# A change to a kernel

A Trainium2 kernel in raw Bass. Each change is traced through the code before it is run; then its result is given, and at the end why.

## The inputs

From the reference program:

~~~python
kernel_name = 'mk_adaln_attn_ffn_d1_seqx_r2_f6b2fd'
~~~

The reference program's inputs, by name, type and shape:

~~~text
x: float32 [8, 512, 512]
itok_B_0_30: int32 [8]
condB_zX: float32 [8]
condB_zY: float32 [8]
condB_zR: float32 [8]
L0_cond_weights: float32 [32, 512, 512]
L0_attn_time_maa_k: float32 [1, 1, 512]
L0_attn_time_maa_v: float32 [1, 1, 512]
L0_attn_time_maa_r: float32 [1, 1, 512]
L0_attn_time_maa_g: float32 [1, 1, 512]
L0_attn_time_decay: float32 [16, 1]
L0_attn_time_faaaa: float32 [16, 1]
L0_attn_Wr: float32 [512, 512]
L0_attn_Wk: float32 [512, 512]
L0_attn_Wv: float32 [512, 512]
L0_attn_Wg: float32 [512, 512]
L0_attn_Wo: float32 [512, 512]
L0_attn_ln_w: float32 [512]
L0_attn_ln_b: float32 [512]
L0_ffn_Wr: float32 [512, 8]
L0_ffn_br: float32 [8]
L0_ffn_W1: float32 [8, 512, 512]
L0_ffn_b1: float32 [8, 512]
L0_ffn_W2: float32 [8, 512, 512]
L0_ffn_b2: float32 [8, 512]
~~~

## The kernel

This version passes the check below. Parts that the changes do not touch are left out, as marked.

~~~python
from contextlib import ExitStack
import numpy as np
import concourse.bass as bass
from concourse import mybir
F32 = mybir.dt.float32
F32R = mybir.dt.float32r
I32 = mybir.dt.int32
ACT = mybir.ActivationFunctionType
ALU = mybir.AluOpType
AX = mybir.AxisListType
P = 128
B, T, D = 8, 512, 512
KT = D // P
H, N = 16, 32
G = P // N
E = 8
CAP = B * T // E
EW = D + 4
META_GATE, META_TOKEN = D, D + 1
TRASH_ROWS = 2 * CAP
# ... lines 21 to 27 stand in the diff
C_EOFF = C_PRI + E
C_TOK = C_EOFF + E
C_TRASH = C_TOK + KT
CW = C_TRASH + 2 * KT
def shape_constants():
# ... lines 33 to 36 left out
    parts = [p == q, p < q, p // N == q // N, np.maximum(q - p - 1, 0), q > p, q + 0 * p,
             P - 1 - p, one * (E - np.arange(E)), one * (CAP * np.arange(E)), B * T + KT * p + r,
             B * T + KT * p + r + 1, B * T + CAP + KT * p + r + 1]
# ... lines 40 to 42 left out
class Step:
    def __init__(self, reg, off):
        self.reg, self.off = reg, off
    def __sub__(self, k):
        return Step(self.reg, self.off - k)
    def __add__(self, k):
        return Step(self.reg, self.off + k)
    def at(self, per, k):
        return self.reg * per + (self.off * per + k)
    def exists(self):
        return not isinstance(self.reg, int) or 0 <= self.reg + self.off < B
    def index(self):
        return self.reg + self.off
def wait(eng, sem, value):
    if isinstance(value, int) and value <= 0:
        return
    eng.wait_ge(sem, value)
def build(nc, x, subj, zxyr, wcond, maa, wproj, wo, decay_heads, decay_rows, bonus, ln_wb, router_w,
# ... lines 61 to 63 left out
    with ctx:
        def sb(name, shape, dt=F32):
            return ctx.enter_context(nc.sbuf_tensor(name, shape, dt))
        def sb_a(name, shape, dt=F32):
            return attention_memory.enter_context(nc.sbuf_tensor(name, shape, dt))
        def sb_e(name, shape, dt=F32):
            return experts_memory.enter_context(nc.sbuf_tensor(name, shape, dt))
        def sem(name):
            return ctx.enter_context(nc.semaphore(name))
# ... lines 73 to 78 left out
        maa_sb = sb("maa_sb", [P, 4, KT])
# ... lines 80 to 85 left out
        zq = sb("zq", [P, 2, B])
        rw_sb = sb("rw_sb", [P, KT, E])
        rb_sb = sb("rb_sb", [P, E])
        subj_sb = sb("subj_sb", [1, B], I32)
# ... lines 90 to 93 left out
        trash = sb("trash", [P, KT])
        slot_i = sb("slot_i", [P, KT], I32)
        b1_sb = sb("b1_sb", [P, E, KT])
# ... lines 97 to 131 stand in the diff
        ht = sb_e("ht", [P, KT, CAP])
        ht_hi = sb_e("ht_hi", [P, KT, CAP], F32R)
        ht_lo = sb_e("ht_lo", [P, KT, CAP], F32R)
        res = sb_e("res", [P, 2, KT, D])
        b2_sb = sb_e("b2_sb", [P, 2, D])
        experts_memory.close()
        bank = [ctx.enter_context(nc.psum_tensor(f"bank{i}", [P, 512], F32)) for i in range(8)]
        LOW, HIGH = bank[:4], bank[4:]
# ... lines 140 to 145 left out
        s_xw = sem("s_xw")
        s_wp = [sem(f"s_wp{i}") for i in range(5)]
# ... lines 148 to 154 left out
        s_cond = sem("s_cond")
# ... lines 156 to 159 left out
        s_log = sem("s_log")
        s_pre = sem("s_pre")
        s_sc = sem("s_sc")
        s_ktr = sem("s_ktr")
        s_kv = sem("s_kv")
# ... lines 165 to 170 stand in the diff
        s_sq = sem("s_sq")
        s_sd = sem("s_sd")
        s_aff = sem("s_aff")
# ... lines 174 to 180 stand in the diff
        s_nrm = sem("s_nrm")
        s_wv = sem("s_wv")
        s_x1 = sem("s_x1")
# ... lines 184 to 188 left out
        s_rbd = sem("s_rbd")
# ... lines 190 to 208 left out
        block = ctx.enter_context(nc.Block())
        N_ZERO = 16 * (E + 2)
        N_TAB = 2 + 2 * H + 3
        n_cst, n_cst2 = 6 * 16, 5 * 16
        def used_wait(eng, b, p, tt):
            if tt < KT - 1:
# ... lines 215 to 220 stand in the diff
            with eng.Fori(0, B - 3) as i:
                body(Step(i, 2))
            for b in range(B - 1, B + 2):
                body(Step(0, b))
        def load_weights(sp, t, e):
            n = t.index() * 2 + e
            sp.dma_start(w_raw[:, e, 0, :, :],
                         w1[bass.ds(n, 1)].rearrange("a (k p) f -> p (a k) f", p=P)).then_inc(s_we[e], 16)
            sp.dma_start(w_raw[:, e, 1, :, :],
                         w2[bass.ds(n, 1)].rearrange("a (k p) f -> p (a k) f", p=P)).then_inc(s_we[e], 16)
        def load_rows(sp, t, e):
            n = t.index() * 2 + e
            sp.dma_start(rows_sb[:, e, :],
                         slots[bass.ds(n * CAP, CAP)].rearrange("(p r) c -> p (r c)", r=KT)).then_inc(s_ein[e], 16)
            sp.dma_start(b2_sb[:, e, :], b2[bass.ds(n, 1)].to_broadcast([P, D])).then_inc(s_ein[e], 16)
        @block.sync
        def _(sp):
# ... lines 238 to 241 left out
            sp.dma_start(bonus_sb[:], bonus.to_broadcast([P, H])).then_inc(s_cst, 16)
            sp.dma_start(maa_sb[:], maa).then_inc(s_cst, 16)
            sp.dma_start(zs[:], zxyr.to_broadcast([P, 3, B])).then_inc(s_cst, 16)
# ... lines 245 to 254 stand in the diff
            sp.dma_start(rb_sb[:], router_b.to_broadcast([P, E])).then_inc(s_cst2, 16)
            sp.dma_start(b1_sb[:], b1).then_inc(s_cst2, 16)
# ... lines 257 to 265 stand in the diff
                    wait(sp, s_lv, (b - 2).at(4, 4))
                    wait(sp, s_lq, (b - 2).at(4, 4))
                    wait(sp, s_store, (b - 2).at(16, 16))
                    sp.dma_start(x1h[:, 1:KT + 1, :],
                                 x[bass.ds((b - 1).index(), 1)].rearrange("a (p r) t -> (a p) r t", r=KT)
                                 ).then_inc(s_resid, 16)
                    sp.wait_ge(s_x1, (b - 1).at(4, 4))
                    sp.dma_start(out[bass.ds((b - 1).index() * T, T)].rearrange("(p r) t -> p r t", r=KT),
                                 x1h[:, 1:KT + 1, :]).then_inc(s_store, 16)
                    for lo, hi in ((1, 113), (113, P)):
                        sp.dma_start(x1h[lo:hi, 0, :], x1h[lo - 1:hi - 1, KT, :]).then_inc(s_halo, 16)
                    for lo, hi in ((0, 112), (112, P - 1)):
# ... lines 278 to 291 stand in the diff
                        load_weights(sp, Step(0, 0), e)
                body(Step(0, b))
            sp.wait_ge(s_scat, 64 * B + N_ZERO)
            for e in range(2):
                load_rows(sp, Step(0, 0), e)
            with sp.Fori(0, E // 2 - 1) as i:
                for e in range(2):
                    sp.wait_ge(s_wlo, Step(i, 0).at(4, 2 * e + 2))
                    load_weights(sp, Step(i, 1), e)
                for e in range(2):
                    sp.wait_ge(s_etr, Step(i, 0).at(8, 4 * e + 4))
                    sp.wait_ge(s_tok, Step(i, 0).at(8, 4 * e + 4))
                    sp.wait_ge(s_b2, Step(i, 0).at(8, 4 * e + 4))
                    load_rows(sp, Step(i, 1), e)
# ... lines 306 to 334 stand in the diff
                        ins.then_inc(s_used, 1)
            def output_product(b):
                pe.wait_ge(s_wp[4], 16)
                pe.wait_ge(s_z, b.at(4, 4))
                for r in range(KT):
                    nxt = b + 1
                    if nxt.exists():
                        pe.wait_ge(s_pev, nxt.at(16, 4 * PR_ + r + 1))
                    else:
# ... lines 344 to 350 stand in the diff
                for k in range(KT):
                    if (b + 2).exists():
                        wait(pe, s_pev, (b + 2).at(16, 4 * PG_ + k + 1))
# ... lines 354 to 359 left out
                    for r in range(KT):
                        last = pe.transpose(HIGH[k][:, r * P:(r + 1) * P], du[:, r, k * P:(k + 1) * P], ident)
                    last.then_inc(s_dtr, 1)
# ... lines 363 to 367 left out
                for k in range(KT):
                    pe.wait_ge(s_dev, b.at(4, k + 1))
                    for r in range(KT):
                        last = pe.matmul(LOW[0][:, r * E:(r + 1) * E], dut[:, k % 2, r * P:(r + 1) * P],
# ... lines 372 to 374 left out
            def prefix(b):
# ... lines 376 to 378 left out
                pe.matmul(LOW[1][:, 0:E], tri, cnt[:], start=True, stop=False, skip_group_check=True)
                pe.matmul(LOW[1][:, E:2 * E], ones[:], cnt[:], start=False, stop=True,
                          skip_group_check=True).then_inc(s_pre, 1)
            def scores(b, c):
                for g in range(KT):
# ... lines 384 to 386 left out
                        pe.wait_ge(s_dev, (b - 2).at(4, g + 1))
                    else:
                        pe.wait_ge(s_pev, b.at(16, 4 * PG_ + g + 1))
# ... lines 390 to 396 stand in the diff
                    wait(pe, s_st, b.at(5, (1, 2)[c - 1]))
                elif (b - 1).exists():
                    pe.wait_ge(s_x1, (b - 1).at(4, 3))
                else:
                    pe.wait_ge(s_pev, b.at(16, 4 * PR_ + 3))
            def k_transpose(b, c):
                bank_of_state(b, c)
                for g in range(KT):
                    last = pe.transpose(LOW[2][:, g * P:(g + 1) * P], kr[:, 0, g, c * P:(c + 1) * P], ident)
                last.then_inc(s_ktr, 1)
            def state_product(b, c):
                pe.wait_ge(s_kdec, b.at(3, c + 1))
                for g in range(KT):
                    last = pe.matmul(LOW[2][:, g * P:(g + 1) * P], kdec[:, g * P:(g + 1) * P],
# ... lines 411 to 421 left out
            def from_state(b, c):
# ... lines 423 to 425 left out
                for g in range(KT):
                    last = pe.matmul(LOW[c % 2][:, g * P:(g + 1) * P], state[:, c % 2, g, :], rdec[:, c % 2, g, :],
                                     start=g == 0, stop=False, skip_group_check=True)
                last.then_inc(s_inter, 1)
            def from_scores(b, c):
                if c == 0:
                    bank_of_y(b, 0)
                for g in range(KT):
                    pe.wait_ge(s_mask, b.at(16, 4 * c + g + 1))
                    for i in range(G):
                        h0 = g * P + i * N
                        last = pe.matmul(LOW[c % 2][i * N:(i + 1) * N, g * P:(g + 1) * P], v_sb[:, c, h0:h0 + N],
# ... lines 438 to 443 left out
            def cond_bank(b, m):
                if m > 0:
                    pe.wait_ge(s_hev, (b + 1).at(4, m))
                elif (b - 1).exists():
                    pe.wait_ge(s_x1, (b - 1).at(4, 4))
                else:
                    pe.wait_ge(s_pev, b.at(16, 4 * PR_ + 4))
            def body(b):
# ... lines 452 to 471 left out
                if b.exists():
                    project(b, PK_, LOW, free_k)
                    project(b, PR_, LOW, free_r)
                if (b - 1).exists():
                    output_product(b - 1)
                if b.exists():
                    project(b, PG_, HIGH, free_g)
                if (b - 2).exists():
                    logits(b - 2)
                if not b.exists():
                    if (b - 2).exists():
# ... lines 483 to 488 stand in the diff
                    if c > 0:
# ... lines 490 to 496 stand in the diff
                        variance(b, c - 1)
                    if c < KT - 1:
                        state_product(b, c)
# ... lines 500 to 502 left out
            for m in range(KT):
                if m == 0:
                    pe.wait_ge(s_cst, n_cst)
# ... lines 506 to 515 stand in the diff
                for k in range(KT):
                    if not first:
                        pe.wait_ge(s_relu, t.at(16, 8 * (e - 1) + 2 * k + 2))
                    for r in range(KT):
                        last = pe.transpose(LOW[k][:, r * P:(r + 1) * P], rows[:, r, k * P:(k + 1) * P], ident)
                    last.then_inc(s_etr, 1)
            def e_up(t, e):
                pe.wait_ge(s_wlo, t.at(4, 2 * e + 1))
                pe.wait_ge(s_xlo, t.at(8, 4 * e + 4))
                for k in range(KT):
                    for m in range(KT):
                        ins = split_product(LOW[m][:], w_hi[:, e, 0, k, m * P:(m + 1) * P],
# ... lines 528 to 531 left out
            def e_down(t, e, part, first):
                if part == 0:
                    pe.wait_ge(s_wlo, t.at(4, 2 * e + 2))
                for m in (2 * part, 2 * part + 1):
                    pe.wait_ge(s_hlo, t.at(8, 4 * e + m + 1))
                    for r in range(KT):
                        if m == 0 and not first:
                            pe.wait_ge(s_b2, t.at(8, 4 * (e - 1) + r + 1))
                        ins = split_product(HIGH[r][:], ht_hi[:, m, r * P:(r + 1) * P],
# ... lines 541 to 562 left out
        def _(act):
# ... lines 564 to 571 left out
            for g in range(KT):
                act.activation(rpow[:, g, :], cst[:, C_Q:C_Q + P], ACT.Exp,
                               scale=rate_p[:, 1, g:g + 1]).then_inc(s_exp, 1)
            act.activation(wpow[:], rate_p[:, 1, :], ACT.Exp, scale=float(P)).then_inc(s_exp, 1)
            def h_evac(b, m, src):
                if m == 0:
                    wait(act, s_mix, (b - 1).at(16, 16))
                act.wait_ge(s_cond, b.at(4, m + 1))
                act.activation(hs[:, m, 1:T + 1], src[:], ACT.Copy).then_inc(s_hev, 1)
            def w_high(t, e, w):
# ... lines 582 to 590 stand in the diff
                    if m == 0:
                        if p == PV_:
# ... lines 593 to 598 stand in the diff
                        act.activation(zt[:, m, :].rearrange("p (r q) -> p r q", r=KT),
                                       banks[m][:].rearrange("p (q r) -> p r q", r=KT), ACT.Gelu).then_inc(s_pev, 1)
                    else:
                        o = v_sb[:, m, :] if p == PV_ else kr[:, p - PK_, m, :]
                        act.activation(o, banks[m][:], ACT.Copy).then_inc(s_pev, 1)
# ... lines 604 to 609 stand in the diff
                act.wait_ge(s_tab, N_TAB)
                act.activation(lq[:, r % 2, :], x1h[:, r + 1, :], ACT.Identity, bias=zq[:, 1, bass.ds(b.index(), 1)],
                               scale=zq[:, 0, bass.ds(b.index(), 1)]).then_inc(s_lq, 1)
            def du_evac(b):
                for k in range(KT):
                    act.wait_ge(s_dtr, b.at(4, k + 1))
                    if k >= 2:
# ... lines 617 to 654 stand in the diff
                    act.wait_ge(s_z, b.at(4, c - 1))
                else:
                    wait(act, s_z, b.at(4, c - 2 + 1))
                act.activation(yc[:, c % 2, :], LOW[c % 2][:], ACT.Copy).then_inc(s_sq, 1)
                wait(act, s_nrm, b.at(8, 2 * c))
                act.activation(sq[:], LOW[c % 2][:], ACT.Square).then_inc(s_sq, 1)
# ... lines 661 to 666 stand in the diff
                    act.activation(y, y, ACT.Identity, bias=lnwb[:, 1, g:g + 1], scale=lnwb[:, 0, g:g + 1]).then_inc(s_aff, 1)
            attention_bodies(act, body)
            def e_evac(t, e):
                for k in range(KT):
                    act.wait_ge(s_etr, t.at(8, 4 * e + k + 1))
                    act.activation(xt_hi[:, k, :], LOW[k][:], ACT.Copy).then_inc(s_xhi, 1)
            def e_relu(t, e, first):
                for m in range(KT):
# ... lines 675 to 680 left out
                    act.activation(ht[:, m, :], LOW[m][:], ACT.Relu, bias=b1_col).then_inc(s_relu, 1)
# ... lines 682 to 701 left out
        def _(dve):
# ... lines 703 to 709 left out
            dve.tensor_scalar(blk_mean[:], blk, 1.0 / N, None, ALU.mult).then_inc(s_init, 1)
            dve.wait_ge(s_exp, 2)
            dve.tensor_scalar(rate_h[:, 1, :], rate_h[:, 0, :], HUGE_RATE, -1.0, ALU.min, ALU.mult).then_inc(s_tab, 1)
            dve.tensor_scalar(rate_p[:, 1, :], rate_p[:, 0, :], HUGE_RATE, -1.0, ALU.min, ALU.mult).then_inc(s_tab, 1)
            for h in range(H):
                d = decay[:, h // G, h % G, :]
                dve.wait_ge(s_exp, 2 + h + 1)
                dve.tensor_tensor(d, d, cst[:, C_GT:C_GT + P], ALU.mult).then_inc(s_tab, 1)
            for h in range(H):
                d = decay[:, h // G, h % G, :]
                dve.wait_ge(s_tab, 2 + h + 1)
                dve.scalar_tensor_tensor(d, ident, bonus_sb[:, h:h + 1], d, ALU.mult, ALU.add).then_inc(s_tab, 1)
            n_tab = N_TAB - 3
            dve.tensor_scalar(zq[:, 0, :], zs[:, 2, :], -1.0, None, ALU.mult).then_inc(s_tab, 1)
# ... lines 724 to 744 stand in the diff
                dve.tensor_tensor(lqr, lqr, y, ALU.mult).then_inc(s_lap, 1)
                dve.wait_ge(s_lap, b.at(20, 5 * r + 3))
                dve.scalar_tensor_tensor(lqr, lhr, zs[:, 0, bass.ds(s, 1)], lqr, ALU.mult, ALU.add).then_inc(s_lap, 1)
                dve.wait_ge(s_lap, b.at(20, 5 * r + 4))
                dve.wait_ge(s_lv, b.at(4, r + 1))
                dve.scalar_tensor_tensor(du[:, r, 0:D], lvr, zs[:, 1, bass.ds(s, 1)], lqr, ALU.mult,
                                         ALU.add).then_inc(s_lap, 1)
            def residual(b):
                dve.wait_ge(s_resid, b.at(16, 16))
                for r in range(KT):
                    dve.wait_ge(s_o, b.at(4, r + 1))
                    dve.tensor_tensor(x1h[:, r + 1, :], LOW[r][:], x1h[:, r + 1, :], ALU.add).then_inc(s_x1, 1)
# ... lines 757 to 760 left out
            def router(b, part):
# ... lines 762 to 769 left out
                mx, cm, se, gate, pn, en, keep, slot = (rs[:, i, :] for i in range(8))
# ... lines 771 to 815 left out
                a = step(dve.tensor_tensor(slot, slot, keep, ALU.mult))
                after(a)
                dve.wait_ge(s_scat, b.at(64, N_ZERO))
                a = step(dve.tensor_tensor(slot_i[:], slot, trash[:], ALU.add))
                assert a == 24
                step(dve.tensor_scalar(du[:, :, META_TOKEN], trash[:], 1.0 - B * T, None, ALU.add))
                after(25)
                step(dve.tensor_scalar(trash[:], trash[:], float(T), None, ALU.add))
                step(dve.tensor_copy(du[:, :, META_GATE], gate))
                for r in range(KT):
                    step(dve.tensor_scalar(du[:, r, 0:D], du[:, r, 0:D], gate[:, r:r + 1], None, ALU.mult))
# ... lines 827 to 839 stand in the diff
                    dve.wait_ge(s_pv, b.at(16, 4 * (c - 1) + i + 1))
                else:
                    wait(dve, s_pv, b.at(16, i - 3))
                dve.tensor_tensor(att[:, i, :], HIGH[i][:], decay[:, i, :, :].rearrange("p h q -> p (h q)"),
                                  ALU.mult).then_inc(s_mask, 1)
            def k_decay(b, c):
                dve.wait_ge(s_ktr, b.at(3, c + 1))
                wait(dve, s_kv, b.at(3, c))
                dve.tensor_tensor(kdec[:].rearrange("p (h n) -> p h n", n=N), LOW[2][:].rearrange("p (h n) -> p h n", n=N),
                                  kpow[:].unsqueeze(2).to_broadcast([P, H, N]), ALU.mult).then_inc(s_kdec, 1)
            def state_step(b, c):
                dve.wait_ge(s_kv, b.at(3, c + 1))
                new = st_new[:] if c else state[:, 1, :, :].rearrange("p g q -> p (g q)")
                if c == 0:
                    wait(dve, s_inter, b.at(3, 0))
                    wait(dve, s_wst, b.at(2, 0))
                dve.tensor_tensor(new.rearrange("p (g q) -> p g q", g=KT), LOW[2][:].rearrange("p (g q) -> p g q", g=KT),
                                  blk.unsqueeze(1).to_broadcast([P, KT, P]), ALU.mult).then_inc(s_st, 1)
                if c:
                    dve.wait_ge(s_st, b.at(5, 2 * c))
                    dve.wait_ge(s_wst, b.at(2, c))
                    dst = state[:, (c + 1) % 2, :, :].rearrange("p g q -> p (g q)")
                    dve.tensor_tensor(dst, st_new[:], st_old[:], ALU.add).then_inc(s_st, 1)
            def w_low(t, e, w):
                dve.wait_ge(s_whi, t.at(4, 2 * e + w + 1))
                dve.tensor_tensor(w_lo[:, e, w, :, :], w_raw[:, e, w, :, :], w_hi[:, e, w, :, :].bitcast(F32),
                                  ALU.subtract).then_inc(s_wlo, 1)
            def divide(b, c):
                dve.wait_ge(s_sd, b.at(4, c + 1))
                dve.reciprocal(sq[:], sq[:]).then_inc(s_nrm, 1)
# ... lines 870 to 925 stand in the diff
                dve.wait_ge(s_ein[e], t.at(32, 32))
                wait(dve, s_add[e], t.at(64, 0))
                dve.tensor_scalar(tok_f[:, e, :], rows[:, :, META_TOKEN], 0.0, None, ALU.is_equal).then_inc(s_tok, 1)
                dve.wait_ge(s_tok, t.at(8, 4 * e + 1))
                dve.tensor_tensor(tok_f[:, e, :], tok_f[:, e, :],
                                  cst[:, C_TRASH + e * KT:C_TRASH + (e + 1) * KT], ALU.mult).then_inc(s_tok, 1)
                dve.tensor_copy(gate_e[:, e, :], rows[:, :, META_GATE]).then_inc(s_tok, 1)
                dve.wait_ge(s_tok, t.at(8, 4 * e + 3))
                dve.scalar_tensor_tensor(tok_i[:, e, :], tok_f[:, e, :], -1.0, rows[:, :, META_TOKEN], ALU.add,
                                         ALU.add).then_inc(s_tok, 1)
            def x_low(t, e):
                for k in range(KT):
                    dve.wait_ge(s_xhi, t.at(8, 4 * e + k + 1))
                    dve.tensor_tensor(xt_lo[:, k, :], LOW[k][:], xt_hi[:, k, :].bitcast(F32),
                                      ALU.subtract).then_inc(s_xlo, 1)
# ... lines 941 to 968 left out
            with dve.Fori(0, E // 2 - 2) as i:
                pair(Step(i, 1), False)
            pair(Step(0, E // 2 - 1), True)
        @block.gpsimd
        def _(pool):
# ... lines 974 to 976 left out
            for e in range(2):
                at = B * T + e * CAP
                pool.dma_start(out[at:at + CAP].rearrange("(p r) c -> p r c", r=KT), du[:, :, 0:D]).then_inc(s_scat, 16)
            pool.wait_ge(s_cst2, n_cst2)
# ... lines 981 to 991 stand in the diff
                    wait(pool, s_inter, b.at(3, 0))
                pool.tensor_tensor(rdec[:, c % 2, :, :], kr[:, 1, :, c * P:(c + 1) * P], rpow[:], ALU.mult).then_inc(s_rdec, 1)
            def state_decay(b, c):
                pool.wait_ge(s_st, b.at(5, 2 * c - 1))
                pool.tensor_tensor(st_old[:].rearrange("p (g q) -> p g q", g=KT), state[:, c % 2, :, :],
                                   wpow[:].unsqueeze(2).to_broadcast([P, KT, P]), ALU.mult).then_inc(s_wst, 1)
            def z_product(b, c):
                pool.wait_ge(s_aff, b.at(16, 4 * c + 4))
                pool.wait_ge(s_pev, b.at(16, 16))
                q = P // KT
                z = zt[:].rearrange("p g (r q) -> p g r q", r=KT)[:, :, :, c * q:(c + 1) * q]
                pool.tensor_tensor(z, yc[:, c % 2, :].rearrange("p (g q r) -> p g r q", g=KT, r=KT), z,
                                   ALU.mult).then_inc(s_z, 1)
            def scatter(b):
                pool.wait_ge(s_rt, b.at(NR, NR))
                pool.sem_inc(s_pool_on, 1)
                pool.wait_ge(s_scat, N_ZERO)
                for r in range(KT):
# ... lines 1010 to 1018 stand in the diff
                if (b - 2).exists():
                    scatter(b - 2)
                if b.exists():
                    state_decay(b, 1)
# ... lines 1023 to 1029 stand in the diff
                pool.wait_ge(s_tok, t.at(8, 4 * e + 4))
                for r in range(KT):
                    pool.wait_ge(s_gate, t.at(8, 4 * e + r + 1))
                    pool.sem_inc(s_pool_on, 1)
                    pool.wait_ge(s_store, 16 * B)
                    pool.indirect_dma_start(out, bass.IndirectOffsetOnAxis(tok_i[:, e, r:r + 1], 0),
                                            res[:, e, r, :], None, compute_op=ALU.add).then_inc(s_add[e], 16)
            with pool.Fori(0, E // 2) as i:
                for e in range(2):
                    add_rows(Step(i, 0), e)
# ... lines 1040 to 1079 left out
~~~

## The check

Each version is built for the chip and then run in the instruction-level simulator with its race detector on. The run must end, and the outputs must be finite and agree with the reference within bounds. A version can fail by a data race, a semaphore race, a deadlock, NaN or inf, wrong values, a read of memory that it has not written, or a refusal by the build. The simulator fills memory that was never written with NaN and refuses most reads of bytes that still belong to an earlier tile.

## Change 1, to the kernel above

~~~diff
--- before.py
+++ after.py
@@ -21,7 +21,7 @@
 GN_EPS = 1e-5 * 64
 HUGE_RATE = 1e30
 PV_, PK_, PR_, PG_ = range(4)
-RING = 8
+RING = 4
 C_ID, C_TRI, C_BLK, C_LAG, C_GT, C_Q = (128 * i for i in range(6))
 C_TAIL = 6 * 128
 C_PRI = C_TAIL + 1
@@ -97,35 +97,40 @@
         tok_f = sb("tok_f", [P, 2, KT])
         tok_i = sb("tok_i", [P, 2, KT], I32)
         gate_e = sb("gate_e", [P, 2, KT])
-        wts = sb_a("wts", [P, 5, KT, D])
-        xw = sb_a("xw", [P, 2, KT * EW])
+        p_hi = sb_a("p_hi", [P, 4, KT, D], F32R)
+        p_lo = sb_a("p_lo", [P, 4, KT, D], F32R)
+        wo_sb = sb_a("wo_sb", [P, KT, D])
+        with ExitStack() as overlaid:
+            xw = overlaid.enter_context(nc.sbuf_tensor("xw", [P, 2, KT, T], F32))
+        mix_hi = sb_a("mix_hi", [P, RING, T], F32R)
+        mix_lo = sb_a("mix_lo", [P, RING, T], F32R)
         hs = sb_a("hs", [P, KT, T + 1])
-        mix = sb_a("mix", [P, RING, T])
         kr = sb_a("kr", [P, 2, KT, T])
         v_sb = sb_a("v_sb", [P, KT, D])
+        att = sb_a("att", [P, KT, G * P])
         decay = sb_a("decay", [P, KT, G, P])
-        att = sb_a("att", [P, KT, G * P])
-        rbd = sb_a("rbd", [P, 2, KT, G, P])
+        rbd = sb_a("rbd", [P, KT, G, P])
         rdec = sb_a("rdec", [P, 2, KT, P])
         kdec = sb_a("kdec", [P, D])
         state = sb_a("state", [P, 2, KT, P])
         st_new = kdec
         st_old = sb_a("st_old", [P, D])
+        mixed = (kdec, st_old)
         zt = sb_a("zt", [P, KT, T])
         yc = sb_a("yc", [P, 2, D])
         sq = sb_a("sq", [P, D])
         x1h = sb_a("x1h", [P, KT + 2, D])
         du = sb_a("du", [P, KT, EW])
-        lh = sb_a("lh", [P, 2, D])
-        lv = sb_a("lv", [P, 2, D])
-        lq = sb_a("lq", [P, 2, D])
+        rpow = sb_a("rpow", [P, KT, P])
+        lv, lq = att[:, 0:2, :], att[:, 2:4, :]
+        lh = rdec[:].rearrange("p c g q -> p c (g q)")
         dut = lh
-        rpow = sb_a("rpow", [P, KT, P])
+        p_raw = (att[:], zt[:], x1h[:, 0:KT, :], kr[:, 1, :, :])
         attention_memory.close()
         w_raw = sb_e("w_raw", [P, 2, 2, KT, D])
-        sb_e("o_weights", [P, KT, D])
+        w_hi = sb_e("w_hi", [P, 2, 2, KT, D], F32R)
+        sb_e("under_wo_sb", [P, KT, D])
         rows_sb = sb_e("rows_sb", [P, 2, KT * EW])
-        w_hi = sb_e("w_hi", [P, 2, 2, KT, D], F32R)
         w_lo = sb_e("w_lo", [P, 2, 2, KT, D], F32R)
         xt_hi = sb_e("xt_hi", [P, KT, CAP], F32R)
         xt_lo = sb_e("xt_lo", [P, KT, CAP], F32R)
@@ -165,6 +170,8 @@
         s_inter = sem("s_inter")
         s_pv = sem("s_pv")
         s_var = sem("s_var")
+        s_phi = sem("s_phi")
+        s_mhi = sem("s_mhi")
         s_pev = sem("s_pev")
         s_hev = sem("s_hev")
         s_dev = sem("s_dev")
@@ -174,7 +181,9 @@
         s_lq = sem("s_lq")
         s_rex = sem("s_rex")
         s_diff = sem("s_diff")
+        s_mixed = sem("s_mixed")
         s_mix = sem("s_mix")
+        s_plo = sem("s_plo")
         s_mask = sem("s_mask")
         s_kdec = sem("s_kdec")
         s_st = sem("s_st")
@@ -215,6 +224,9 @@
                 wait(eng, s_used, b.at(12, 3 * p + tt + 1))
             else:
                 wait(eng, s_proj, b.at(16, 4 * p + 4))
+        def after_attention(eng, b):
+            if b.exists():
+                eng.wait_ge(s_pv, b.at(16, 16))
         def attention_bodies(eng, body):
             for b in range(2):
                 body(Step(0, b))
@@ -245,10 +257,13 @@
             sp.wait_ge(s_subj, 16)
             def load_xw(b):
                 s = sp.value_load(subj_sb[0:1, bass.ds(b.index(), 1)], min_val=0, max_val=wcond.shape[0] - 1)
-                sp.dma_start(xw[:, 0, 0:KT * T],
-                             x[bass.ds(b.index(), 1)].rearrange("a (p r) t -> (a p) (r t)", r=KT)).then_inc(s_xw, 16)
-                sp.dma_start(xw[:, 1, 0:KT * T],
-                             wcond[bass.ds(s, 1)].rearrange("a (p r) t -> (a p) (r t)", r=KT)).then_inc(s_xw, 16)
+                xs = x[bass.ds(b.index(), 1)].rearrange("a (p r) t -> (a p) r t", r=KT)
+                ws = wcond[bass.ds(s, 1)].rearrange("a (p r) t -> (a p) r t", r=KT)
+                for r in range(KT):
+                    if (b - 1).exists():
+                        used_wait(sp, b - 1, PG_, r)
+                    sp.dma_start(xw[:, 0, r, :], xs[:, r, :]).then_inc(s_xw, 16)
+                    sp.dma_start(xw[:, 1, r, :], ws[:, r, :]).then_inc(s_xw, 16)
             load_xw(Step(0, 0))
             sp.dma_start(lnwb[:], ln_wb).then_inc(s_cst2, 16)
             sp.dma_start(rw_sb[:], router_w.rearrange("(k p) e -> p k e", p=P)).then_inc(s_cst2, 16)
@@ -257,9 +272,9 @@
             sp.dma_start(trash[:], consts[:, C_TOK:C_TOK + KT]).then_inc(s_cst2, 16)
             for p in range(5):
                 src = wproj[p] if p < 4 else wo
-                sp.dma_start(wts[:, p, :, :], src.rearrange("(k p) o -> p k o", p=P)).then_inc(s_wp[p], 16)
-            sp.wait_ge(s_cond, 4)
-            load_xw(Step(0, 1))
+                dst = p_raw[p] if p < 4 else wo_sb[:]
+                sp.dma_start(dst, src.rearrange("(k p) o -> p k o", p=P)).then_inc(s_wp[p], 16)
+            sp.wait_ge(s_plo, PR_ + 1)
             def body(b):
                 if (b - 1).exists():
                     wait(sp, s_lap, (b - 2).at(20, 20))
@@ -278,14 +293,13 @@
                         sp.dma_start(x1h[lo:hi, KT + 1, :], x1h[lo + 1:hi + 1, 1, :]).then_inc(s_halo, 16)
                     sp.dma_start(x1h[0:1, 0, :], x1h[0:1, 2, :]).then_inc(s_halo, 16)
                     sp.dma_start(x1h[P - 1:P, KT + 1, :], x1h[P - 1:P, KT - 1, :]).then_inc(s_halo, 16)
-                if (b + 2).exists():
-                    sp.wait_ge(s_cond, (b + 1).at(4, 4))
-                    load_xw(b + 2)
+                if b.exists() and (b + 1).exists():
+                    load_xw(b + 1)
             for b in range(2):
                 body(Step(0, b))
-            with sp.Fori(0, B - 4) as i:
+            with sp.Fori(0, B - 3) as i:
                 body(Step(i, 2))
-            for b in range(B - 2, B + 2):
+            for b in range(B - 1, B + 2):
                 if b == B:
                     sp.wait_ge(s_proj, 16 * B)
                     for e in range(2):
@@ -306,29 +320,30 @@
             sp.wait_ge(s_store, 16 * B)
         @block.tensor
         def _(pe):
+            def split_product(dst, lhs_hi, lhs_lo, rhs_hi, rhs_lo, start, stop):
+                pe.matmul(dst, lhs_hi, rhs_hi, start=start, stop=False)
+                pe.matmul(dst, lhs_hi, rhs_lo, start=False, stop=False)
+                return pe.matmul(dst, lhs_lo, rhs_hi, start=False, stop=stop)
             def cond_tile(b, m, dst):
-                xv = xw[:, 0, 0:KT * T].rearrange("p (r t) -> p r t", r=KT)
-                wv = xw[:, 1, 0:KT * T].rearrange("p (r t) -> p r t", r=KT)
                 if m == 0:
-                    pe.wait_ge(s_xw, b.at(32, 32))
+                    pe.wait_ge(s_xw, b.at(128, 128))
                 for r in range(KT):
-                    last = pe.matmul(dst[:], xv[:, r, m * P:(m + 1) * P], wv[:, r, :], start=r == 0, stop=r == KT - 1)
+                    last = pe.matmul(dst[:], xw[:, 0, r, m * P:(m + 1) * P], xw[:, 1, r, :], start=r == 0, stop=r == KT - 1)
                 last.then_inc(s_cond, 1)
             def project(b, p, banks, free):
-                wait(pe, s_wp[p], 16)
-                if p == PV_:
-                    pe.wait_ge(s_wv, 3)
+                pe.wait_ge(s_plo, p + 1)
                 for tt in range(KT):
                     pe.wait_ge(s_mix, b.at(16, 4 * p + tt + 1))
-                    mx = mix[:, (4 * p + tt) % RING, :]
+                    j = (4 * p + tt) % RING
                     for m in range(KT):
                         if tt == 0:
                             free(m)
+                        ms = slice(m * P, (m + 1) * P)
                         if p == PV_:
-                            lhs, rhs = mx[:, m * P:(m + 1) * P], wts[:, p, tt, :]
+                            operands = (mix_hi[:, j, ms], mix_lo[:, j, ms], p_hi[:, p, tt, :], p_lo[:, p, tt, :])
                         else:
-                            lhs, rhs = wts[:, p, tt, m * P:(m + 1) * P], mx
-                        ins = pe.matmul(banks[m][:], lhs, rhs, start=tt == 0, stop=tt == KT - 1)
+                            operands = (p_hi[:, p, tt, ms], p_lo[:, p, tt, ms], mix_hi[:, j, :], mix_lo[:, j, :])
+                        ins = split_product(banks[m][:], *operands, tt == 0, tt == KT - 1)
                         if tt == KT - 1:
                             ins.then_inc(s_proj, 1)
                     if tt < KT - 1:
@@ -344,7 +359,7 @@
                         wait(pe, s_sd, b.at(4, 4))
                         wait(pe, s_st, b.at(5, 5))
                     for k in range(KT):
-                        last = pe.matmul(LOW[r][:], zt[:, k, r * P:(r + 1) * P], wts[:, 4, k, :],
+                        last = pe.matmul(LOW[r][:], zt[:, k, r * P:(r + 1) * P], wo_sb[:, k, :],
                                          start=k == 0, stop=k == KT - 1)
                     last.then_inc(s_o, 1)
             def logits(b):
@@ -390,7 +405,7 @@
                     if g == 0:
                         pe.wait_ge(s_rbd, b.at(16, 4 * c + 4))
                     pe.matmul(HIGH[g][:], kr[:, 0, g, c * P:(c + 1) * P],
-                              rbd[:, c % 2, g, :, :].rearrange("p i q -> p (i q)"), start=True,
+                              rbd[:, g, :, :].rearrange("p i q -> p (i q)"), start=True,
                               stop=True).then_inc(s_sc, 1)
             def bank_of_state(b, c):
                 if c > 0:
@@ -483,6 +498,9 @@
                         prefix(b - 2)
                     return
                 for c in range(KT):
+                    if c == KT - 1 and (b + 1).exists():
+                        cond_bank(b, c)
+                        cond_tile(b + 1, c, LOW[3])
                     scores(b, c)
                     if c < KT - 1:
                         k_transpose(b, c)
@@ -490,7 +508,7 @@
                         from_scores(b, c - 1)
                     elif (b - 2).exists():
                         prefix(b - 2)
-                    if (b + 1).exists():
+                    if c < KT - 1 and (b + 1).exists():
                         cond_bank(b, c)
                         cond_tile(b + 1, c, LOW[3])
                     if c > 0:
@@ -506,10 +524,6 @@
                     pe.wait_ge(s_init, 2)
                 cond_tile(Step(0, 0), m, LOW[m])
             attention_bodies(pe, body)
-            def split_product(dst, lhs_hi, lhs_lo, rhs_hi, rhs_lo, start, stop):
-                pe.matmul(dst, lhs_hi, rhs_hi, start=start, stop=False)
-                pe.matmul(dst, lhs_hi, rhs_lo, start=False, stop=False)
-                return pe.matmul(dst, lhs_lo, rhs_hi, start=False, stop=stop)
             def e_transpose(t, e, first):
                 pe.wait_ge(s_ein[e], t.at(32, 32))
                 rows = rows_sb[:, e, :].rearrange("p (r c) -> p r c", r=KT)
@@ -582,9 +596,27 @@
                 if w == 0:
                     act.wait_ge(s_we[e], t.at(32, 32))
                 act.activation(w_hi[:, e, w, :, :], w_raw[:, e, w, :, :], ACT.Copy).then_inc(s_whi, 1)
+            def mix_high(b, t):
+                j = t - RING
+                if t == 0:
+                    act.wait_ge(s_cond, b.at(4, 4))
+                used_wait(act, b if j >= 0 else b - 1, (j % 16) // 4, j % 4)
+                act.wait_ge(s_mixed, b.at(16, t + 1))
+                act.activation(mix_hi[:, t % RING, :], mixed[t % 2][:], ACT.Copy).then_inc(s_mhi, 1)
+            def p_high(p):
+                if p == PV_:
+                    act.wait_ge(s_wv, 3)
+                else:
+                    act.wait_ge(s_wp[p], 16)
+                act.activation(p_hi[:, p, :, :], p_raw[p], ACT.Copy).then_inc(s_phi, 1)
+            p_high(PV_)
             act.wait_ge(s_init, 2)
             for m in range(KT):
                 h_evac(Step(0, 0), m, LOW[m])
+            for t in range(KT):
+                mix_high(Step(0, 0), t)
+            for p in (PK_, PR_, PG_):
+                p_high(p)
             def proj_evac(b, p, banks):
                 for m in range(KT):
                     act.wait_ge(s_proj, b.at(16, 4 * p + m + 1))
@@ -593,6 +625,7 @@
                             wait(act, s_pv, b.at(16, 0))
                         if p == PR_:
                             wait(act, s_rbd, b.at(16, 0))
+                            act.wait_ge(s_plo, PG_ + 1)
                         if p == PG_:
                             wait(act, s_o, b.at(4, 0))
                     if p == PG_:
@@ -604,6 +637,7 @@
             def lap_factor(b, r):
                 if r == 0:
                     act.wait_ge(s_x1, b.at(4, 4))
+                    after_attention(act, b + 1)
                 if r >= 2:
                     act.wait_ge(s_lap, b.at(20, 5 * (r - 2) + 5))
                 act.sem_inc(s_act_on, 1)
@@ -617,38 +651,64 @@
                         act.wait_ge(s_log, b.at(4, k - 1))
                     act.activation(dut[:, k % 2, :], HIGH[k][:], ACT.Copy).then_inc(s_dev, 1)
             def body(b):
-                if b.exists():
+                now, before, last = b.exists(), (b - 1).exists(), (b - 2).exists()
+                if last:
+                    lap_factor(b - 2, 0)
+                    lap_factor(b - 2, 1)
+                if now:
+                    mix_high(b, 4)
+                    mix_high(b, 5)
                     proj_evac(b, PV_, HIGH)
-                if (b - 1).exists():
+                if before:
                     deviation(b - 1, KT - 1)
-                if not b.exists() and (b - 1).exists():
+                if not now and before:
                     act.wait_ge(s_pv, 16 * B)
                     for e in range(2):
                         for w in range(2):
                             w_high(Step(0, 0), e, w)
-                if (b - 2).exists():
-                    lap_factor(b - 2, 0)
-                    lap_factor(b - 2, 1)
-                if b.exists():
+                if now:
+                    mix_high(b, 6)
+                if before:
+                    affine(b - 1, KT - 1)
+                if now:
+                    mix_high(b, 7)
+                if last:
+                    lap_factor(b - 2, 2)
+                if now:
+                    mix_high(b, 8)
                     proj_evac(b, PK_, LOW)
-                if (b - 2).exists():
-                    lap_factor(b - 2, 2)
+                    mix_high(b, 9)
+                if last:
                     lap_factor(b - 2, 3)
-                if b.exists():
+                if now:
+                    mix_high(b, 10)
+                    mix_high(b, 11)
                     proj_evac(b, PR_, LOW)
+                    for t in range(12, 16):
+                        mix_high(b, t)
                     proj_evac(b, PG_, HIGH)
                 if (b - 2).exists():
                     du_evac(b - 2)
                     act.wait_ge(s_rt, (b - 2).at(NR, 3))
                     act.activation(lg[:, 2, :, :], lg[:, 1, :, :], ACT.Exp).then_inc(s_rex, 1)
                 if b.exists():
-                    for c in range(KT + 1):
+                    for c in range(KT):
+                        if c == KT - 1 and (b + 1).exists():
+                            h_evac(b + 1, c, LOW[3])
+                            mix_high(b + 1, 0)
                         if c > 0:
                             squares(b, c - 1)
-                        if c < KT and (b + 1).exists():
+                        if c < KT - 1 and (b + 1).exists():
                             h_evac(b + 1, c, LOW[3])
-                        if 0 < c < KT:
+                        if c == KT - 1 and (b + 1).exists():
+                            mix_high(b + 1, 1)
+                        if c > 0:
                             deviation(b, c - 1)
+                            affine(b, c - 1)
+                    if (b + 1).exists():
+                        mix_high(b + 1, 2)
+                        mix_high(b + 1, 3)
+                    squares(b, KT - 1)
             def squares(b, c):
                 act.wait_ge(s_pv, b.at(16, 4 * c + 4))
                 if c >= 2:
@@ -661,6 +721,7 @@
             def deviation(b, c):
                 act.wait_ge(s_var, b.at(4, c + 1))
                 act.activation(sq[:], LOW[c % 2][:], ACT.Sqrt, bias=eps[:]).then_inc(s_sd, 1)
+            def affine(b, c):
                 act.wait_ge(s_nrm, b.at(8, 2 * c + 2))
                 for g in range(KT):
                     y = yc[:, c % 2, g * P:(g + 1) * P]
@@ -724,21 +785,29 @@
             dve.tensor_tensor(zq[:, 1, :], zs[:, 0, :], zs[:, 1, :], ALU.add).then_inc(s_tab, 1)
             dve.wait_ge(s_tab, n_tab + 2)
             dve.scalar_tensor_tensor(zq[:, 1, :], zq[:, 1, :], -2.0, zs[:, 2, :], ALU.mult, ALU.add).then_inc(s_tab, 1)
-            def mixing(b, p):
-                for tt in range(KT):
-                    j = 4 * p + tt - RING
-                    m = mix[:, (4 * p + tt) % RING, :]
-                    if p == PV_:
-                        dve.wait_ge(s_hev, b.at(4, tt + 1))
-                    used_wait(dve, b if j >= 0 else b - 1, (j % 16) // 4, j % 4)
-                    dve.tensor_tensor(m, hs[:, tt, 0:T], hs[:, tt, 1:T + 1], ALU.subtract).then_inc(s_diff, 1)
-                    dve.wait_ge(s_diff, b.at(16, 4 * p + tt + 1))
-                    dve.scalar_tensor_tensor(m, m, maa_sb[:, p, tt:tt + 1], hs[:, tt, 1:T + 1],
-                                             ALU.mult, ALU.add).then_inc(s_mix, 1)
+            def mixed_tile(b, t):
+                p, tt = t // 4, t % 4
+                m = mixed[t % 2][:]
+                if p == PV_:
+                    dve.wait_ge(s_hev, b.at(4, tt + 1))
+                dve.tensor_tensor(m, hs[:, tt, 0:T], hs[:, tt, 1:T + 1], ALU.subtract).then_inc(s_diff, 1)
+                dve.wait_ge(s_diff, b.at(16, t + 1))
+                dve.scalar_tensor_tensor(m, m, maa_sb[:, p, tt:tt + 1], hs[:, tt, 1:T + 1],
+                                         ALU.mult, ALU.add).then_inc(s_mixed, 1)
+            def mixed_low(b, t):
+                dve.wait_ge(s_mhi, b.at(16, t + 1))
+                dve.tensor_tensor(mix_lo[:, t % RING, :], mixed[t % 2][:], mix_hi[:, t % RING, :].bitcast(F32),
+                                  ALU.subtract).then_inc(s_mix, 1)
+            def p_low(p):
+                dve.wait_ge(s_phi, p + 1)
+                dve.tensor_tensor(p_lo[:, p, :, :], p_raw[p], p_hi[:, p, :, :].bitcast(F32),
+                                  ALU.subtract).then_inc(s_plo, 1)
             def laplacian(b, r):
                 y = x1h[:, r + 1, :]
                 s = b.index()
                 lhr, lvr, lqr = lh[:, r % 2, :], lv[:, r % 2, :], lq[:, r % 2, :]
+                if r == 0:
+                    after_attention(dve, b + 1)
                 dve.tensor_tensor(lhr[:, 1:D - 1], y[:, 0:D - 2], y[:, 2:D], ALU.add).then_inc(s_lap, 1)
                 dve.tensor_scalar(lhr[:, 0:D:D - 1], y[:, 1:D - 1:D - 3], 2.0, None, ALU.mult).then_inc(s_lap, 1)
                 dve.wait_ge(s_lq, b.at(4, r + 1))
@@ -827,13 +896,10 @@
                 assert n[0] == NR
             def r_spread(b, c):
                 dve.wait_ge(s_pev, b.at(16, 12))
-                if c >= 2:
-                    dve.wait_ge(s_sc, b.at(16, 4 * (c - 2) + 4))
-                else:
-                    wait(dve, s_sc, b.at(16, 4 * (c - 2) + 4))
+                wait(dve, s_sc, b.at(16, 4 * c))
                 for i in range(G):
                     hp = slice(i * N, (i + 1) * N)
-                    dve.tensor_copy(rbd[hp, c % 2, :, i, :], kr[hp, 1, :, c * P:(c + 1) * P]).then_inc(s_rbd, 1)
+                    dve.tensor_copy(rbd[hp, :, i, :], kr[hp, 1, :, c * P:(c + 1) * P]).then_inc(s_rbd, 1)
             def mask(b, c, i):
                 dve.wait_ge(s_sc, b.at(16, 4 * c + i + 1))
                 if c > 0:
@@ -870,56 +936,70 @@
                 dve.wait_ge(s_nrm, b.at(8, 2 * c + 1))
                 dve.tensor_tensor(yc[:, c % 2, :], yc[:, c % 2, :], sq[:], ALU.mult).then_inc(s_nrm, 1)
             def body(b):
-                if (b - 2).exists():
+                now, before, last = b.exists(), (b - 1).exists(), (b - 2).exists()
+                if last:
                     dve.wait_ge(s_halo, (b - 2).at(96, 96))
                     dve.wait_ge(s_scat, (b - 2).at(64, N_ZERO))
-                for p in (PK_, PR_, PG_):
-                    if b.exists():
-                        mixing(b, p)
-                    if p == PK_ and (b - 1).exists():
+                for t in range(4, 16):
+                    if now:
+                        mixed_tile(b, t)
+                    if last and t in (4, 5, 9, 11):
+                        laplacian(b - 2, (4, 5, 9, 11).index(t))
+                    if t == 7 and before:
                         divide(b - 1, KT - 1)
-                    if (b - 2).exists():
-                        laplacian(b - 2, p - 1)
-                if (b - 2).exists():
-                    laplacian(b - 2, 3)
-                if b.exists():
+                    if now:
+                        mixed_low(b, t)
+                if now:
                     r_spread(b, 0)
-                    r_spread(b, 1)
-                if (b - 1).exists():
+                if before:
                     residual(b - 1)
-                if (b - 2).exists():
+                if last:
                     router(b - 2, 0)
-                if not b.exists() and (b - 1).exists():
+                if not now and before:
                     for e in range(2):
                         for w in range(2):
                             w_low(Step(0, 0), e, w)
-                if not b.exists():
+                if not now:
                     router(b - 2, 1)
                     return
                 for c in range(KT):
+                    v_mix = c == KT - 1 and (b + 1).exists()
+                    if v_mix:
+                        mixed_tile(b + 1, 0)
                     for i in range(G):
                         mask(b, c, i)
                         if i == 0 and c < KT - 1:
                             k_decay(b, c)
-                    if c < 2:
-                        r_spread(b, c + 2)
+                        if i == 1 and v_mix:
+                            mixed_low(b + 1, 0)
                     if c < KT - 1:
+                        r_spread(b, c + 1)
                         state_step(b, c)
+                    if v_mix:
+                        mixed_tile(b + 1, 1)
                     if c > 0:
                         divide(b, c - 1)
-                    if c == 0 and (b - 2).exists():
+                    if c == 0 and last:
                         router(b - 2, 1)
-                if (b + 1).exists():
-                    mixing(b + 1, PV_)
+                    if v_mix:
+                        mixed_low(b + 1, 1)
+                        for t in (2, 3):
+                            mixed_tile(b + 1, t)
+                            mixed_low(b + 1, t)
             dve.wait_ge(s_cst2, n_cst2)
-            wv = wts[:, PV_, :, :].rearrange("p k (h n) -> p k h n", n=N)
+            wv = p_raw[PV_].rearrange("p k (h n) -> p k h n", n=N)
             dve.wait_ge(s_wp[PV_], 16)
             dve.tensor_reduce(vmean[:], wv, AX.X, ALU.add).then_inc(s_wv, 1)
             dve.wait_ge(s_wv, 1)
             dve.tensor_scalar(vmean[:], vmean[:], 1.0 / N, None, ALU.mult).then_inc(s_wv, 1)
             dve.wait_ge(s_wv, 2)
             dve.tensor_tensor(wv, wv, vmean[:].unsqueeze(3).to_broadcast([P, KT, H, N]), ALU.subtract).then_inc(s_wv, 1)
-            mixing(Step(0, 0), PV_)
+            p_low(PV_)
+            for t in range(KT):
+                mixed_tile(Step(0, 0), t)
+                mixed_low(Step(0, 0), t)
+            for p in (PK_, PR_, PG_):
+                p_low(p)
             attention_bodies(dve, body)
             def tokens(t, e):
                 rows = rows_sb[:, e, :].rearrange("p (r c) -> p r c", r=KT)
@@ -981,11 +1061,15 @@
             pool.wait_ge(s_exp, 2 + H + 1 + KT + 1)
             def vertical(b, r):
                 pool.wait_ge(s_halo, b.at(96, 96))
+                if r == 0:
+                    after_attention(pool, b + 1)
                 if r >= 2:
                     pool.wait_ge(s_lap, b.at(20, 5 * (r - 2) + 5))
                 pool.tensor_tensor(lv[:, r % 2, :], x1h[:, r, :], x1h[:, r + 2, :], ALU.add).then_inc(s_lv, 1)
             def r_decay(b, c):
                 pool.wait_ge(s_pev, b.at(16, 12))
+                if c == 1 and (b - 2).exists():
+                    pool.wait_ge(s_log, (b - 2).at(4, 4))
                 if c >= 3:
                     pool.wait_ge(s_inter, b.at(3, c - 2))
                 else:
@@ -1010,9 +1094,11 @@
                     pool.indirect_dma_start(slots, bass.IndirectOffsetOnAxis(slot_i[:, r:r + 1], 0),
                                             du[:, r, :], None).then_inc(s_scat, 16)
             def body(b):
-                if (b - 2).exists():
-                    for r in range(KT):
+                for r in range(KT):
+                    if (b - 2).exists():
                         vertical(b - 2, r)
+                    if r == 1 and (b - 1).exists():
+                        z_product(b - 1, KT - 1)
                 if b.exists():
                     r_decay(b, 1)
                     r_decay(b, 2)
@@ -1023,7 +1109,7 @@
                     z_product(b, 0)
                     r_decay(b, 3)
                     state_decay(b, 2)
-                    for c in range(1, KT):
+                    for c in range(1, KT - 1):
                         z_product(b, c)
             attention_bodies(pool, body)
             def add_rows(t, e):
~~~

### Trace

1. Inventory, in diff order.
- `RING` goes from 8 to 4.
- SBUF: `wts` becomes `p_hi`, `p_lo` and `wo_sb`. `xw` is overlaid by `mix_hi`/`mix_lo`. `att` moves ahead of `decay`, and `rbd` is single. `mixed = (kdec, st_old)`, `lv`/`lq` lie in `att`, `lh`/`dut` lie in `rdec`, and `p_raw` borrows `att`, `zt`, `x1h`, `kr`. In the expert layout `w_hi` now precedes `rows_sb`.
- Semaphores `s_phi`, `s_mhi`, `s_mixed`, `s_plo` are new; `after_attention` is new.
- SP: `load_xw` goes in rows, 128 counts per batch; weights load into `p_raw`.
- PE: split projections; the last `cond_tile` moves ahead of `scores`.
- ACT: `mix_high`, `p_high`; `affine` split off.
- DVE: `mixed_tile`, `mixed_low`, `p_low`; `r_spread` and the body reordered.
- Pool: `vertical`, `r_decay` and `z_product` gain waits or move.

2. Does the attention space grow? Old tensors: 40 KiB `wts`, 16 KiB `mix`, 16 KiB `rbd`, 12 KiB for `lh`, `lv`, `lq`. New: 64 KiB `p_hi`+`p_lo`, 8 KiB `wo_sb`, 16 KiB shared by `xw` and mix, 8 KiB `rbd`, nothing for `lh`, `lv`, `lq`. The sum falls from about 196 KiB to 192 KiB.

3. `xw` against `mix_hi`/`mix_lo`. `xw[:, 0, r]` is `mix_hi` slot r and `xw[:, 1, r]` is `mix_lo` slot r. Loading batch b+1 waits `used_wait(sp, b - 1, PG_, r)` as seen from the loaded batch; for r=0 that is `s_used` 12b+10, and for r=3 `s_proj` 16b+16. Those are the last readers of the slots. The reverse direction is held by `act.wait_ge(s_cond, b.at(4, 4))` at t=0, and DVE writes `mix_lo` only after `s_mhi`. The overlay is ordered.

4. Ring of 4 and the `mixed` pair. `mix_high(b,4)` waits for V tt=0; t=8 waits for K tt=0; t=12 for R tt=0. `mixed_tile` t=6 reuses buffer 0 after `mixed_low(4)` waited `s_mhi`, so the ACT read is over. At c=3 `mixed_tile(b+1,0)` overwrites `kdec`, whose PE reader finished before `state_step(b,2)` (`s_kv`), and `st_old` was last read by that DVE step. `state_decay(b,1)` waits `s_st` 5b+1, which DVE posts after t=15. No overlap.

5. Could c=3 deadlock? PE does `cond_tile` 3 after `s_hev` 3, then `scores(3)`. ACT does `h_evac` 3, `mix_high` 0, `squares(2)`, `mix_high` 1, `deviation(2)`, `affine(2)`. DVE does `mixed_tile` 0, masks 0 and 1, `mixed_low` 0, masks 2 and 3, `mixed_tile` 1, `divide(2)`, `mixed_low` 1. `squares(2)` needs `s_pv` 12, from masks of c=2. `deviation(2)` needs `variance(2)` on PE, which of DVE's c=3 needs only `mixed_tile` 0, through `mix_high` 0 ahead of `squares(2)`. Every wait points backwards.

6. Start of body b. DVE's lap 2 at t=9 needs Pool `vertical` 2, behind `z_product(b-1,3)`, behind `affine(b-1,3)`, behind `mix_high` 6 and the divide at t=7. DVE reaches t=7 without lap 2. `lap_factor` 2 precedes `mix_high` 8 and 3 precedes `mix_high` 10, in time for t=9 and t=11. No cycle in the printed lines; `free_k` is left out.

7. Borrowed buffers. `lv`, `lq`, `lh` of b-2 start after `s_pv` 16b, so batch b-1 no longer reads `att` or `rdec`. Masks of batch b follow the laplacian on DVE, and `r_decay(b,1)` waits for `s_log` of b-2. For `p_raw`: `kr[:, 1]` waits `s_plo` 4, `zt` is written after that in ACT order, `x1h` waits `s_plo` 3, and `att` is first remade by DVE after `p_low`. These close.

8. The expert overlay in bytes from the common base, 4-byte elements. Attention: `p_hi` to 32768, `p_lo` to 65536, `wo_sb` to 73728, mix pair to 90112, `hs` (4·513·4 = 8208) to 98320, `kr` to 114704, `v_sb` to 122896, then `att` from 122896. Experts: `w_raw` to 32768, `w_hi` to 65536, `under_wo_sb` to 73728, `rows_sb` (2·4·516·4 = 16512) to 90240, `w_lo` to 123008. So, unrounded, `w_lo` ends 112 bytes inside `att`. Rounding each tensor to 32 or 64 bytes leaves 96 or 64 bytes of overlap; only coarser rounding would remove it.

9. Is `att` dead once `w_lo` is written? Those bytes are the first of `lv[:, 0, :]`, since `lv` is `att[:, 0:2, :]`. DVE fills `w_lo` for pair 0 in body B, after `residual(b - 1)`. Batch B-1's laplacian comes in body B+1, whose Pool part does `pool.tensor_tensor(lv[:, r % 2, :], ...)` for r=0 and r=2. `after_attention(pool, b + 1)` asks for batch B, which does not exist, so it waits for nothing. The write lands on the end of `w_lo[:, 1, 1, 3, :]`. In the old layout `lv` was separate from `att`, and its place past 143 KiB lay clear of `w_lo`, which then ended at 123008.

10. Is it a race instead? Pool reaches body B+1 only after `scatter(B-2)`, which waits `s_rt` at NR for B-2. Those increments come from `router(b - 2, 1)`, behind the four `w_low` calls on DVE's strict FIFO (stated by the Trainium skill for VectorE), and the DRAIN it describes puts each start after the previous pipe empties. The overwrite therefore follows the store, so it reads as an ordered clobber. The later PE reads follow the router and the scatters that load the rows.

11. Effect. Nothing refills `w_lo` slot 1 before pair 0 uses it: `load_weights` for the next pair waits on `s_wlo`, and the next `w_low` must follow the use. The down product of expert 1 adds `ht_hi` times `w_lo`. For feature rows 384 to 511 and the last columns the small remainder is replaced by sums of two x1 rows. The values stay finite, and the error is of the order of activations.

12. Remaining places. `w_raw` over `p_hi` waits `s_proj` 16·B. `w_hi` over `p_lo` follows ACT's own `s_proj` waits. `rows_sb` waits for all scatters. `rbd` single: `r_spread(c+1)` waits `s_sc` 4(c+1). Its zero fill is in lines left out.

13. Weighing: one fault is found, met on every schedule if the allocator rounds to at most 64 bytes. It is an ordered overwrite with finite data, so the forecast is wrong values in expert 1's share of the output; a race report is the lesser alternative.

Verdict before the run: it gives wrong values (chance of passing: 22 in 100).

### Result

The version read memory that it had not written, or went out of bounds.

~~~text
RuntimeError: Attempt to read data for sbuf tensor w_lo (id: 59) accessed memory that's potentially conflicting with
  - att (line 68, 
~~~

## Trying a fix

Steps 8 and 9 found it. The refused read is of `w_lo`, whose last bytes share memory with the start of `att`; the message is cut after "line 68". The moved `att` line set it off, so `att` must start past 123008, which placing `decay` first supplies.

~~~diff
--- before.py
+++ after.py
@@ -108,6 +108,6 @@
         kr = sb_a("kr", [P, 2, KT, T])
         v_sb = sb_a("v_sb", [P, KT, D])
+        decay = sb_a("decay", [P, KT, G, P])
         att = sb_a("att", [P, KT, G * P])
-        decay = sb_a("decay", [P, KT, G, P])
         rbd = sb_a("rbd", [P, KT, G, P])
         rdec = sb_a("rdec", [P, 2, KT, P])
~~~

Both tensors take 8192 bytes, so the total and all later addresses stay. `att` starts behind `decay`, clear of `w_lo`, and meets only `xt_hi` and `xt_lo`, written after all scatters. The end of `w_lo` now lies on `decay`, last read by masks that `s_pv` 16·B covers through `w_high`. The remaining risk is a fault further on, such as `b2_sb` loading over `x1h` behind the last store on the same queue. Chance of passing: 88 in 100.

The patched version passed the check.

The run confirms that placing `decay` before `att` ends the refused read; the patched version was not run on a chip. It cures the fault, since the scratch in `att` now lies past the end of `w_lo`. It adds no wait and gives up only the change's order of these two tensors. The feared clash of `b2_sb` with `x1h` brought no report. No other printed place needs mending.

## Why change 1 failed

The deciding rule comes from the check: once bytes are rewritten through another tensor, most later reads of them through the first tensor are refused, however well the two writes are ordered. The operands that read `w_lo` stand in left-out lines; by the place of the bytes, the likely reader is `split_product` in `e_down` of expert 1. Before the change `lv` was a tensor of its own, beyond the expert weights, so Pool's late sums could not reach them.

By the code a chip would be harmed too: sums of x1 rows would replace weight remainders. Not run.

The trace in hindsight. Steps 8 to 11 reached the real fault. Step 13 went wrong: it turned the "ordered overwrite with finite data" into wrong values and assumed that the run would reach the comparison. The check refuses most reads of bytes that belong to another tile, and the rows load behind every scatter, so the reader had to come after the overwrite. A refused read ranked ahead of any wrong output.

Step 10 leans on the DRAIN for the order of the overwrite. The Trainium skill says the DRAIN is not a data-visibility fence, so the order rests better on the wait on `s_rt` through `scatter`, together with DVE's in-order queue, which puts the router behind the four `w_low` calls.

To carry over. When two overlaid SBUF layouts are reordered or scratch is aliased into one of them, add up each tensor's byte range and check the last read or write through every alias against the first write of the tensor laid over it. Where this simulator tracks ownership of bytes, forecast such an ordered clobber, when the overwritten tensor is read afterwards, as a refused read rather than as wrong values.
